# A change to a kernel

A Trainium2 kernel in raw Bass. Each change is traced through the code before it is run; then its result is given, and at the end why.

## The inputs

The reference program's inputs, by name, type and shape:

~~~text
x: float32 [8, 512, 256]
condB_tauraws: float32 [8]
cond_256: float32 [8, 64]
condB_bn2: float32 [8]
cond_1024: float32 [8, 256]
itok_B_0_2: int32 [8]
L0_cond_tau_ctx: float32 []
L0_cond_Wg: float32 [256, 512]
L0_cond_bg: float32 [256]
L0_cond_Wn1: float32 [64, 256]
L0_cond_bn1: float32 [64]
L0_cond_Wsoma: float32 [256, 256]
L0_cond_bsoma: float32 [256]
L0_cond_Wtemp: float32 [256, 256]
L0_cond_btemp: float32 [256]
L0_cond_Wout: float32 [256, 256]
L0_cond_gamma: float32 [256]
L0_cond_beta: float32 [256]
L1_cond_expert_wi: float32 [4, 256, 1024]
L1_cond_expert_wo: float32 [4, 1024, 256]
L1_cond_share_wi: float32 [3, 256, 1024]
L1_cond_share_wo: float32 [3, 1024, 256]
L1_cond_gate_vecs: float32 [3, 4]
L1_cond_gate_w1: float32 [1024, 256]
L1_cond_gate_w2: float32 [256, 4]
~~~

## The kernel

This version passes the check below. Parts that the changes do not touch are left out, as marked.

~~~python
from contextlib import ExitStack
import numpy as np
import concourse.bass as bass
from concourse import mybir
ALU = mybir.AluOpType
ACT = mybir.ActivationFunctionType
F32 = mybir.dt.float32
F32R = mybir.dt.float32r
I32 = mybir.dt.int32
AX_X = mybir.AxisListType.X
P = 128
B, T, E = 8, 512, 256
CT = E // P
D = 8
H1 = P // 2
F = 1024
NE = 4
NS = 3
TYPES = 3
KEPT = NS + NE
TILES = 4 * NE
FFNS = NS + 2
UF = F // 2
UT = UF // P
UNITS = FFNS * F // UF
# ... lines 26 to 28 left out
NU = 4
TT = T // P
LN_EPS = 1e-5
W_N1, W_N2, W_GATE, W_SOMA, W_TEMP, W_OUT, W_ALL = np.cumsum(
    [0, CT * P, P, 2 * CT * E, CT * E, CT * E, CT * E]).tolist()
W_PARTS = (slice(0, W_GATE), slice(W_GATE, W_SOMA), slice(W_SOMA, W_ALL))
(C_BG, C_BSOMA, C_BTEMP, C_GAMMA, C_BETA, C_BN1, C_BN2, C_BLEND, C_TAU, C_GV, C_ALL) = np.cumsum(
# ... lines 36 to 74 stand in the diff
AUX_BANKS = {"mod_hidden": (0,), "mod": (1,), "gate_hidden": (0,)}
GATING = {"gate_hidden", "gate_logits", "gate_exp", "gate_part", "gate_soft",
          "mix0", "mix1", "mix2", "mix3", "store"}
def later(count):
# ... lines 79 to 97 left out
def build(nc, x, w_ctx, params, types_row, types_all, shared_wi, shared_wo, expert_wi, expert_wo,
          gate_w1, gate_w2, out):
    mod_scratch = nc.dram_tensor("mod_scratch", [D, T], F32, kind="Internal").ap()
    split_wi = nc.dram_tensor("split_wi", [KEPT, 2, P, 2 * CT * UF], F32, kind="Internal").ap()
    split_wo = nc.dram_tensor("split_wo", [KEPT, 2, P, 2 * UT * E], F32, kind="Internal").ap()
    with ExitStack() as ctx:
        def sb(name, shape, dt=F32):
            return ctx.enter_context(nc.sbuf_tensor(name, shape, dt))
        def sem(name):
            return ctx.enter_context(nc.semaphore(name))
        def sems(name, n):
            return [sem(f"{name}{i}") for i in range(n)]
        raw_wi = sb("raw_wi", [P, 2, CT * UF])
        raw_wo = sb("raw_wo", [P, 2, UT * E])
        wi = sb("wi", [P, 2, 2, CT * UF], F32R)
        wo = sb("wo", [P, 2, 2, UT * E], F32R)
        ex = sb("ex", [P, 2, 2, CT * UF])
        hid_hi = sb("hid_hi", [P, NU, T], F32R)
        hid_lo = sb("hid_lo", [P, NU, T], F32R)
        wc_hi = sb("wc_hi", [P, W_ALL], F32R)
        wc_lo = sb("wc_lo", [P, W_ALL], F32R)
# ... lines 119 to 124 left out
        x2 = sb("x2", [P, 2, CT, T])
        x2_hi = sb("x2_hi", [P, 2, CT, T], F32R)
        x2_lo = sb("x2_lo", [P, 2, CT, T], F32R)
# ... lines 128 to 133 left out
        temporal = sb("temporal", [P, CT, T])
        soma = sb("soma", [P, CT, T])
        gates = sb("gates", [P, CT, T])
        trace = sb("trace", [P, CT, T])
# ... lines 138 to 140 left out
        mod = sb("mod", [D, T])
        modb = sb("modb", [P, 2, 2, T])
# ... lines 143 to 145 left out
        alpha = sb("alpha", [P, D + 1])
        blend_w = sb("blend_w", [P, CT, D])
# ... lines 148 to 168 left out
        ps_up = [ctx.enter_context(nc.psum_tensor(f"ps_up{i}", [P, T], F32)) for i in range(NU)]
        ps_down = [ctx.enter_context(nc.psum_tensor(f"ps_down{i}", [P, T], F32)) for i in range(CT)]
        ps_aux = [ctx.enter_context(nc.psum_tensor(f"ps_aux{i}", [P, T], F32)) for i in range(2)]
        par_loaded = sem("par_loaded")
        types_loaded = sem("types_loaded")
        wc_loaded = sems("wc_loaded", len(W_PARTS))
# ... lines 175 to 180 left out
        wc_hi_last = sem("wc_hi_last")
        wc_ready = sems("wc_ready", len(W_PARTS))
        wi_loaded = sems("wi_loaded", 2)
        wo_loaded = sems("wo_loaded", 2)
        wi_landed = sems("wi_landed", 2)
        wo_landed = sems("wo_landed", 2)
# ... lines 187 to 195 stand in the diff
        wo_ready = sem("wo_ready")
        up_done = sem("up_done")
        hid_hi_ready = sem("hid_hi_ready")
        hid_ready = sem("hid_ready")
# ... lines 200 to 202 left out
        aux_ready = sems("aux_ready", 2)
        aux_free = sems("aux_free", 2)
# ... lines 205 to 214 left out
        mod_ready = sem("mod_ready")
        mod_stored = sem("mod_stored")
        modb_loaded = sems("modb_loaded", 2)
        wgate_ready = sem("wgate_ready")
        gated_ready = sem("gated_ready")
        ema_in = sem("ema_in")
        ema_trace = sem("ema_trace")
        ema_sum = sem("ema_sum")
# ... lines 223 to 264 left out
        open_trace = sem("open_trace")
# ... lines 266 to 275 left out
        open_x1_hi = sem("open_x1_hi")
        open_soma1 = sem("open_soma1")
        open_x1_split = sem("open_x1_split")
# ... lines 279 to 289 left out
        def f32(ap):
            return ap.bitcast(F32)
        def y_at(i, parity):
            return 4 if i == 1 and parity else i
        wi_hi, wi_lo = wi[:, :, 0, :], wi[:, :, 1, :]
        wo_hi, wo_lo = wo[:, :, 0, :], wo[:, :, 1, :]
        select = gpart[0:D, :].rearrange("d (s p) -> d s p", s=OPEN_SPREAD)
        raw_wc = y[:, :, :, :].rearrange("p i c t -> p (i c t)")
# ... lines 298 to 302 left out
        def half(h):
# ... lines 304 to 306 left out
        def drive(eng, mixture, beside):
# ... lines 308 to 324 left out
            last = Period(None, B - 2, None, 0, [first.uses[m] + (B - 2) * uses[m] for m in range(2)])
# ... lines 326 to 330 left out
        def tile_of(j):
            return j // 4, (j % 4) // 2, j % 2
# ... lines 333 to 340 left out
        def _(sp):
            expert = {}
            def load_raw_wi(u):
                if u > 1:
                    sp.wait_ge(wi_ready, u - 1)
                sp.dma_start(raw_wi[:, u % 2, :], raw_source(shared_wi, expert_wi, u)).then_inc(wi_loaded[u % 2], 16)
            def load_raw_wo(u):
                if u > 1:
                    sp.wait_ge(wo_ready, u - 1)
                sp.dma_start(raw_wo[:, u % 2, :], raw_source(shared_wo, expert_wo, u)).then_inc(wo_loaded[u % 2], 16)
            def pick_expert(b):
                expert["now"] = sp.value_load(types_sb[0:1, b:b + 1], min_val=0, max_val=TYPES - 1)
            def raw_source(shared, experts, u):
                ffn, half = u // 2, u % 2
                if ffn < NS:
                    return shared[ffn, half]
                if (ffn, half) == (NS, 0) and shared is shared_wi:
                    pick_expert(0)
                e = expert["now"] + (ffn - NS)
                return experts[bass.ds(e, 1), half].rearrange("o p f -> (o p) f")
            def keep_wi(u):
                sp.wait_ge(wi_ready, u + 1)
                sp.dma_start(split_wi[u // 2, u % 2], f32(wi[:, u % 2, :, :]).rearrange("p s f -> p (s f)"))\
                    .then_inc(wi_kept[u % 2], 16)
            def keep_wo(u):
                sp.wait_ge(wo_ready, u + 1)
                sp.dma_start(split_wo[u // 2, u % 2], f32(wo[:, u % 2, :, :]).rearrange("p s f -> p (s f)"))\
                    .then_inc(wo_kept[u % 2], 16)
            def load_tile(j):
# ... lines 370 to 380 stand in the diff
                if ffn < NS:
                    if b == 1:
                        sp.wait_ge(kept[u % 2], 16 * (u // 2 + 1))
                    return of[ffn, half]
                if (ffn, half) == (NS, 0) and of is split_wi:
# ... lines 386 to 391 stand in the diff
            def load_wi(b, u):
                b, u, count, buf = unit_of(b, u)
                source = split_source(wi_kept, split_wi, b, u)
                sp.wait_ge(up_done, (count - 1) * UT)
                sp.dma_start(f32(wi[:, buf, :, :]).rearrange("p s f -> p (s f)"), source).then_inc(wi_landed[buf], 16)
            def load_wo(b, u):
                b, u, count, buf = unit_of(b, u)
                source = split_source(wo_kept, split_wo, b, u)
# ... lines 400 to 405 left out
            def mixture(b, k, parity, last):
                m = k // 4
                if b == 0:
# ... lines 409 to 411 left out
                    if k % 4 == 0 and m + 3 < UNITS:
# ... lines 413 to 427 left out
            def beside(step, k, p):
# ... lines 429 to 431 left out
                elif step == "mod":
                    sp.wait_ge(mod_ready, n + 1)
                    sp.dma_start(mod_scratch, mod[:, :]).then_inc(mod_stored, 16)
# ... lines 435 to 484 left out
        def _(pe):
# ... lines 486 to 598 left out
            def fill(place, bank=ps_down[0]):
                for _ in range(FILLERS[place]):
                    pe.matmul(bank[:, 0:P], ones[:, :], ones[:, :], start=True, stop=True)
            def next_x_terms(bank, w, m):
                pe.wait_ge(open_x1_split, 1)
# ... lines 604 to 608 left out
            def opening():
                pe.wait_ge(consts_ready, 1)
                fill("x")
                pe.wait_ge(wc_ready[0], 1)
# ... lines 613 to 616 left out
                pe.wait_ge(wc_ready[1], 1)
# ... lines 618 to 621 left out
                for m in range(CT):
                    if m == 1:
                        pe.wait_ge(modh_split, 1)
                        modulation(ps_up[1][:, :]).then_inc(open_mod, 1)
# ... lines 626 to 630 left out
                pe.wait_ge(mod_ready, 1)
                for d in range(OPEN_SPREAD):
                    pe.matmul(ps_up[d][:, :], select[:, d, :], mod[:, :], start=True, stop=True).then_inc(open_spread, 1)
                pe.wait_ge(wc_ready[2], 1)
                for m in range(CT):
                    for c in range(CT):
                        mm = context(ps_up[2 + m][:, :], W_SOMA + c * E, xg_hi[:, c, :], xg_lo[:, c, :], c == 0,
                                     c == CT - 1, m)
                    mm.then_inc(open_soma, 1)
                for d in range(D - 1):
                    for c in range(CT):
                        at = d * CT + c
                        pe.wait_ge(open_diag, at + 1)
                        pe.wait_ge(open_trace, at + 1)
# ... lines 645 to 650 stand in the diff
                        mm = context(ps_aux[m][:, :], W_TEMP + c * E, ct_hi[:, c, :], ct_lo[:, c, :], c == 0,
                                     c == CT - 1, m)
                    mm.then_inc(open_tgate, 1)
                next_x_terms(ps_aux[0], W_SOMA, 0).then_inc(open_x1_done, 1)
                fill("out")
                for h in range(2):
                    pe.wait_ge(open_sg_split, 3 + h)
                    for t in range(2):
                        for c in range(CT):
                            tok = slice((2 * h + t) * P, (2 * h + t + 1) * P)
                            at = slice(W_OUT + c * E, W_OUT + (c + 1) * E)
                            mm = product(ps_up[h][:, t * E:(t + 1) * E], xg_hi[:, c, tok], xg_lo[:, c, tok],
                                         wc_hi[:, at], wc_lo[:, at], c == 0, c == CT - 1)
                    mm.then_inc(open_out, 1)
                pe.wait_ge(ident_loaded, 16)
                for h in range(2):
                    if h == 0:
                        next_x_terms(ps_aux[1], W_SOMA, 1).then_inc(open_x1_done, 1)
                    else:
                        next_x_terms(ps_down[1], W_N1, 0).then_inc(open_x1_done, 1)
                        fill("normed1")
# ... lines 672 to 696 left out
        def _(act):
            def hi(out_ap, in_ap):
                return act.activation(out_ap, in_ap, ACT.Copy)
            def both(t):
                return t[:, :, :].rearrange("p c t -> p (c t)")
            def wi_round(u):
# ... lines 703 to 705 left out
                if 1 < u < 2 * NS + 2:
                    act.wait_ge(wi_kept[u % 2], 16 * (u // 2))
                hi(wi_hi[:, u % 2, :], raw_wi[:, u % 2, :]).then_inc(wi_hi_ready, 1)
            def wo_round(u):
                act.wait_ge(wo_loaded[u % 2], 16 * (u // 2 + 1))
                if u > 1:
                    act.wait_ge(down_done, (u - 1) * UT)
                if 1 < u < 2 * NS + 2:
                    act.wait_ge(wo_kept[u % 2], 16 * (u // 2))
# ... lines 715 to 721 stand in the diff
                    act.wait_ge(down_done, b * SLOTS + (k + 1 - NU))
                act.activation(hid_hi[:, k % NU, :], ps_up[k % NU][:, :], ACT.Relu).then_inc(hid_hi_ready, 1)
            def read_out(b, ffn, parity):
                act.wait_ge(down_done, b * SLOTS + (ffn + 1) * TPF)
                if later(b * 8):
                    act.wait_ge(mixed, (b - 1) * 8 + (2 * ffn + 2 if ffn else 0))
                if ffn == NS:
                    act.wait_ge(wa_ready, b + 1)
                for c in range(CT):
                    scale = wa_now[:, 0:1] if ffn == NS else 1.0
                    act.activation(y[:, y_at((ffn + 1) % (NS + 1), parity), c, :], ps_down[c][:, :], ACT.Copy, scale=scale)\
                        .then_inc(y_ready, 1)
            def mixture(b, k, parity, last):
                if k % TPF == 0 and k > 0:
                    read_out(b, k // TPF - 1, parity)
                if k + LAG < SLOTS:
                    relu(b, k + LAG)
                elif not last:
# ... lines 740 to 747 left out
            def beside(step, k, p):
                n, f = p.n, p.f
                if step in ("x_hi", "next_x_hi"):
                    m = n + (step == "next_x_hi")
                    act.wait_ge(x_loaded, m * 16 + 16)
                    hi(both(xg_hi), both(xt)).then_inc(x_hi_ready, 1)
                elif step in ("ctx_hi", "next_ctx_hi"):
                    m = n + (step == "next_ctx_hi")
                    act.wait_ge(ctx_ready, m * 2 + 2)
                    hi(both(ct_hi), both(ctxt)).then_inc(ctx_hi_ready, 1)
                elif step == "soma":
                    for c in range(CT):
                        act.wait_ge(aux_ready[c], p.aux[c]["soma"] + 1)
                        act.activation(soma[:, c, :], ps_aux[c][:, :], ACT.Gelu, bias=col(C_BSOMA, c))\
                            .then_inc(aux_free[c], 1)
                elif step == "mod_hidden":
                    act.wait_ge(aux_ready[0], p.aux[0]["mod_hidden"] + 1)
                    act.activation(modh[:, :], ps_aux[0][:, :], ACT.Gelu, bias=col(C_BN1)).then_inc(aux_free[0], 1)
                    act.wait_ge(aux_free[0], p.aux[0]["mod_hidden"] + 1)
                    hi(modh_hi[:, :], modh[:, :]).then_inc(modh_hi_ready, 1)
                elif step == "mod":
                    act.wait_ge(aux_ready[1], p.aux[1]["mod"] + 1)
# ... lines 770 to 776 stand in the diff
                        act.wait_ge(aux_ready[c], p.aux[c][step] + 1)
                        act.activation(gates[:, c, :], ps_aux[c][:, :], ACT.Sigmoid, bias=col(bias, c))\
                            .then_inc(aux_free[c], 1)
                elif step == "temp_hi":
                    act.wait_ge(ema_sum, (n - 1) * (2 * D) + 2 * D)
                    hi(both(ct_hi), both(temporal)).then_inc(temp_hi_ready, 1)
                elif step == "sg_hi":
                    act.wait_ge(sg_ready, (n - 1) * 2 + 2)
                    hi(both(xg_hi), both(gates)).then_inc(sg_hi_ready, 1)
                elif step == "ln_sqrt":
                    act.wait_ge(meanvar_ready, n)
                    act.activation(std[:, :], meanvar[:, :, 1], ACT.Sqrt, bias=eps[:, :]).then_inc(std_ready, 1)
                elif step == "turn":
                    if later((n - 1) * 16):
                        act.wait_ge(out_stored, (n - 1) * 16)
                    for c in range(CT):
                        act.wait_ge(aux_ready[c], p.aux[c]["turn"] + 1)
                        act.activation(x2[:, p.n_parity, c, :], ps_aux[c][:, :], ACT.Identity, bias=col(C_BETA, c),
                                       scale=col(C_GAMMA, c)).then_inc(aux_free[c], 1)
                elif step == "x2_hi":
                    act.wait_ge(x2_ready, n * 2 + 2)
                    hi(both(x2_hi[:, p.n_parity, :, :]), both(x2[:, p.n_parity, :, :])).then_inc(x2_hi_ready, 1)
                elif step == "gate_exp":
                    act.wait_ge(gate_max, f + 1)
                    act.activation(gsig[:, :], logits[:, :], ACT.Sigmoid, bias=gmax[:, :]).then_inc(gate_sig, 1)
            def fetch_table(function):
                act.activation(warmth[:, :], eps[:, :], function).then_inc(warm, 1)
            def opening():
                act.wait_ge(par_loaded, 16)
                act.activation(alpha[:, :], par[:, C_TAU:C_TAU + D + 1], ACT.Exp).then_inc(alpha_exp, 1)
                act.wait_ge(consts_ready, 1)
                for c in range(CT):
                    act.activation(blend_w[:, c, :], par[:, C_BLEND + c * D:C_BLEND + (c + 1) * D], ACT.Exp,
                                   bias=soft[:, c:c + 1], accum_out=soft[:, 2 + c:3 + c]).then_inc(alpha_exp, 1)
                for t in range(TYPES):
                    act.activation(pairs[:, t, :], par[:, C_GV + t * NE:C_GV + (t + 1) * NE], ACT.Exp,
                                   bias=soft[:, 4 + t:5 + t], scale=10.0, accum_out=soft[:, 7 + t:8 + t])\
                        .then_inc(alpha_exp, 1)
                act.wait_ge(x_loaded, 16)
                hi(both(xg_hi), both(xt)).then_inc(x_hi_ready, 1)
# ... lines 817 to 857 left out
                for c in range(CT):
# ... lines 859 to 862 left out
                    for h in range(2):
                        act.wait_ge(open_sg, 2 * c + h + 1)
                        hi(xg_hi[:, c, half(h)], gates[:, c, half(h)]).then_inc(open_sg_hi, 1)
                act.wait_ge(warm, 3)
                fetch_table(ACT.Sqrt)
                def x2_round(h):
                    act.wait_ge(x2_ready, h + 1)
                    hi(x2_hi[:, 0, :, half(h)], x2[:, 0, :, half(h)]).then_inc(open_x2_hi, 1)
# ... lines 871 to 879 left out
                act.activation(modh[:, :], ps_down[1][:, :], ACT.Gelu, bias=col(C_BN1)).then_inc(open_modh, 1)
                act.wait_ge(open_modh, 2)
                hi(modh_hi[:, :], modh[:, :]).then_inc(modh_hi_ready, 1)
                for c in range(CT):
                    act.activation(soma[:, c, :], ps_aux[c][:, :], ACT.Gelu, bias=col(C_BSOMA, c)).then_inc(open_soma1, 1)
            opening()
# ... lines 886 to 890 left out
            for i in MIX_ORDER:
                act.activation(final_gates[:, i * P:(i + 1) * P], ident[:, :], ACT.Copy, scale=g[:, i:i + 1])\
                    .then_inc(final_diag, 1)
        @block.vector
        def _(dve):
            def lo(out_ap, in_ap, hi_ap):
                return dve.tensor_tensor(out_ap, in_ap, f32(hi_ap), ALU.subtract)
            def both(t):
                return t[:, :, :].rearrange("p c t -> p (c t)")
            def relu_lo(b, k):
# ... lines 901 to 906 stand in the diff
                for c in tiles:
                    dve.scalar_tensor_tensor(y[:, 0, c, tokens], ps_down[c][:, tokens], wa_now[:, 1:2], y[:, 0, c, tokens],
                                             ALU.mult, ALU.add).then_inc(done, 1)
# ... lines 910 to 913 left out
            def shared_gate_part(b, parity):
                dve.wait_ge(y_ready, b * 8 + 6)
                for i, q in enumerate((2, 3, 4, 5, 6, 7)):
                    first = y[:, y_at(q // 2, parity), q % 2, 0:1]
                    if i == 0:
                        last = dve.tensor_scalar(gpart[:, :], gw1[:, q, :], first, None, ALU.mult)
                    else:
                        dve.wait_ge(gate_part, b * 8 + i)
                        last = dve.scalar_tensor_tensor(gpart[:, :], gw1[:, q, :], first, gpart[:, :], ALU.mult, ALU.add)
                    last.then_inc(gate_part, 1)
            def mixture(b, k, parity, last):
                if k == 0 and b > 0:
                    add_expert_b(b - 1, slice(0, T), experts_ready)
                if k + LAG < SLOTS:
# ... lines 928 to 934 stand in the diff
            def mix(f, parity, i):
                at = MIX_ORDER.index(i)
                if at == 0:
                    dve.wait_ge(gate_soft, f * 6 + 6)
                for c in range(CT):
                    if at:
                        dve.wait_ge(mixed, f * 8 + (2 * at - 1 + c))
                    dve.scalar_tensor_tensor(x2[:, parity, c, :], y[:, y_at(i, parity), c, :], g[:, i:i + 1], x2[:, parity, c, :],
                                             ALU.mult, ALU.add).then_inc(mixed, 1)
            def final_mix(parity):
                dve.wait_ge(gate_soft, (B - 1) * 6 + 6)
                dve.wait_ge(experts_ready, B * 2)
                for at, i in enumerate(MIX_ORDER):
                    for c, tokens in ((0, slice(0, T)), (1, slice(0, FINAL_OWN))):
                        if at:
                            dve.wait_ge(mixed, (B - 1) * 8 + (2 * at - 1 + c))
                        dve.scalar_tensor_tensor(x2[:, parity, c, tokens], y[:, y_at(i, parity), c, tokens], g[:, i:i + 1],
                                                 x2[:, parity, c, tokens], ALU.mult, ALU.add).then_inc(mixed, 1)
# ... lines 953 to 958 stand in the diff
                    m = n + (step == "next_x_lo")
                    dve.wait_ge(x_hi_ready, m + 1)
                    lo(both(xg_lo), both(xt), both(xg_hi)).then_inc(x_ready, 1)
                elif step in ("ctx_scan", "next_ctx_scan"):
                    m = n + (step == "next_ctx_scan")
                    dve.wait_ge(x_loaded, m * 16 + 16)
                    for c in range(CT):
                        dve.tensor_tensor_scan(ctxt[:, c, :], alpha[:, D:D + 1].broadcast_to([P, T]), xt[:, c, :], 0.0,
                                               ALU.mult, ALU.add).then_inc(ctx_ready, 1)
                elif step in ("ctx_lo", "next_ctx_lo"):
                    m = n + (step == "next_ctx_lo")
                    dve.wait_ge(ctx_hi_ready, m + 1)
                    lo(both(ct_lo), both(ctxt), both(ct_hi)).then_inc(ctx_split, 1)
                elif step == "mod_hidden_lo":
                    dve.wait_ge(modh_hi_ready, n + 1)
                    lo(modh_lo[:, :], modh[:, :], modh_hi[:, :]).then_inc(modh_split, 1)
                elif step == "gated":
                    for c in range(CT):
                        dve.wait_ge(aux_free[c], p.aux[c]["wgate"] + 1)
                        dve.tensor_tensor(gates[:, c, :], gates[:, c, :], xt[:, c, :], ALU.mult).then_inc(gated_ready, 1)
                elif step.startswith("ema_in"):
                    d = int(step[-1])
                    if d == 0:
                        dve.wait_ge(gated_ready, n * 2 + 2)
                    if d % 2 == 0:
                        dve.wait_ge(modb_loaded[d // 2 % 2], (n - 1) * 32 + 16 * (d // 4 + 1))
# ... lines 985 to 1008 stand in the diff
                elif step == "sg":
                    for c in range(CT):
                        dve.wait_ge(aux_free[c], p.aux[c]["tgate"] + 1)
                        dve.tensor_tensor(gates[:, c, :], gates[:, c, :], soma[:, c, :], ALU.mult).then_inc(sg_ready, 1)
                elif step == "sg_lo":
                    dve.wait_ge(sg_hi_ready, n)
                    lo(both(xg_lo), both(gates), both(xg_hi)).then_inc(sg_split, 1)
                elif step == "ln_stats":
# ... lines 1017 to 1021 left out
                    for t in range(TT):
                        last = dve.bn_aggr(meanvar[:, t, :], stats[:, t, :])
                    last.then_inc(meanvar_ready, 1)
                elif step == "ln_norm":
# ... lines 1026 to 1028 left out
                    for t in range(TT):
                        last = dve.tensor_scalar(normed[:, t, :], ps_aux[t // 2][:, (t % 2) * E:(t % 2 + 1) * E],
                                                 meanvar[:, t, 0:1], rstd[:, t:t + 1], ALU.subtract, ALU.mult)
                        if t % 2 == 1:
                            last.then_inc(aux_free[t // 2], 1)
                    dve.wait_ge(aux_free[1], p.aux[1]["out"] + 1)
                    dve.nop().then_inc(normed_ready, 1)
                elif step == "x2":
                    for c in range(CT):
                        dve.wait_ge(aux_free[c], p.aux[c]["turn"] + 1)
                        dve.tensor_tensor(x2[:, p.n_parity, c, :], x2[:, p.n_parity, c, :], xt[:, c, :], ALU.add)\
                            .then_inc(x2_ready, 1)
                elif step == "x2_lo":
                    dve.wait_ge(x2_hi_ready, n)
                    lo(both(x2_lo[:, p.n_parity, :, :]), both(x2[:, p.n_parity, :, :]),
                       both(x2_hi[:, p.n_parity, :, :])).then_inc(x2_split, 1)
# ... lines 1045 to 1115 left out
            def expert_weights():
                dve.wait_ge(types_loaded, 32)
                step(dve.tensor_copy(types_f[:, :], types_b[:, :]))
                dve.wait_ge(alpha_exp, 1 + CT + TYPES)
                step(dve.reciprocal(soft[:, 10:13], soft[:, 7:10]))
                sync()
                for t in range(TYPES):
                    for s in range(2):
                        step(dve.tensor_scalar(pairs_s[:, 2 * t + s:2 * t + s + 1], pairs[:, t, t + s:t + s + 1],
                                               soft[:, 10 + t:11 + t], None, ALU.mult))
                    step(dve.tensor_scalar(picks[:, t, :], types_f[:, :], float(t), None, ALU.is_equal))
                sync()
                for t in range(TYPES):
                    for s in range(2):
                        if t == 0:
                            step(dve.tensor_scalar(wab[:, s, :], picks[:, t, :], pairs_s[:, s:s + 1], None, ALU.mult))
                        else:
                            step(dve.scalar_tensor_tensor(wab[:, s, :], picks[:, t, :], pairs_s[:, 2 * t + s:2 * t + s + 1],
                                                          wab[:, s, :], ALU.mult, ALU.add))
                    sync()
# ... lines 1136 to 1153 left out
            def open_norm_in(h):
                dve.wait_ge(open_out, h + 1)
                for t in range(2):
                    dve.bn_stats(stats[:, 2 * h + t, :], ps_up[h][:, t * E:(t + 1) * E]).then_inc(open_stats, 1)
                for t in range(2):
                    dve.wait_ge(open_stats, 2 * h + t + 1)
                    last = dve.bn_aggr(meanvar[:, 2 * h + t, :], stats[:, 2 * h + t, :])
                last.then_inc(open_meanvar, 1)
            def open_norm_out(h):
# ... lines 1163 to 1166 left out
                for t in range(2):
                    at = 2 * h + t
                    last = dve.tensor_scalar(normed[:, at, :], ps_up[h][:, t * E:(t + 1) * E], meanvar[:, at, 0:1],
                                             rstd[:, at:at + 1], ALU.subtract, ALU.mult)
                last.then_inc(open_normed, 1)
            def open_residual(h):
                dve.wait_ge(open_base, CT)
                dve.wait_ge(open_turn, h + 1)
                for c in range(CT):
                    last = dve.scalar_tensor_tensor(x2[:, 0, c, half(h)], ps_up[2 + h][:, c * HALF:(c + 1) * HALF],
                                                    col(C_GAMMA, c), x2[:, 0, c, half(h)], ALU.mult, ALU.add)
                last.then_inc(x2_ready, 1)
            def open_x2_lo(h):
                dve.wait_ge(open_x2_hi, h + 1)
                return lo(x2_lo[:, 0, :, half(h)], x2[:, 0, :, half(h)], x2_hi[:, 0, :, half(h)])
            def opening():
                maxima_and_decays()
                dve.wait_ge(x_loaded, 16)
                for c in range(CT):
                    dve.tensor_tensor_scan(ctxt[:, c, :], alpha[:, D:D + 1].broadcast_to([P, T]), xt[:, c, :], 0.0,
                                           ALU.mult, ALU.add).then_inc(ctx_ready, 1)
                dve.wait_ge(x_hi_ready, 1)
                lo(both(xg_lo), both(xt), both(xg_hi)).then_inc(x_ready, 1)
                dve.wait_ge(wc_hi_ready, 1)
                lo(wc_lo[:, 0:W_N2], raw_wc[:, 0:W_N2], wc_hi[:, 0:W_N2])
                at = slice(W_N2, W_N2 + P)
                lo(wc_hi[H1:P, at], raw_wc[H1:P, at], wc_hi[H1:P, at]).then_inc(wc_ready[0], 1)
                dve.wait_ge(wc_hi_ready, 2)
                lo(wc_lo[:, W_PARTS[1]], raw_wc[:, W_PARTS[1]], wc_hi[:, W_PARTS[1]]).then_inc(wc_ready[1], 1)
                dve.wait_ge(ctx_hi_ready, 1)
                lo(both(ct_lo), both(ctxt), both(ct_hi)).then_inc(ctx_split, 1)
                dve.wait_ge(modh_hi_ready, 1)
# ... lines 1199 to 1210 stand in the diff
                dve.wait_ge(gated_ready, CT)
                open_input(0)
                for d in range(D):
                    if d + 1 < D:
                        open_input(d + 1)
                    open_scan(d)
                total = open_traces[(D - 1) % len(open_traces)]
                for c in range(CT):
                    dve.wait_ge(open_trace, (D - 1) * CT + c + 1)
                    dve.wait_ge(open_sum, (D - 2) * CT + c + 1)
                    dve.wait_ge(blend_ready, CT)
                    dve.scalar_tensor_tensor(total[:, c, :], total[:, c, :], blend_w[:, c, D - 1:D], ps_down[c][:, :],
                                             ALU.mult, ALU.add).then_inc(open_temp, 1)
# ... lines 1224 to 1229 stand in the diff
                        dve.tensor_tensor(gates[:, c, half(h)], gates[:, c, half(h)], soma[:, c, half(h)], ALU.mult)\
                            .then_inc(open_sg, 1)
# ... lines 1232 to 1237 stand in the diff
                open_norm_out(1)
                open_residual(0)
# ... lines 1240 to 1250 stand in the diff
            for _ in way:
# ... lines 1252 to 1289 stand in the diff
    import concourse.bacc as bacc
    from concourse.bass_utils import run_bass_kernel_spmd
    a = {k: np.asarray(v) for k, v in inputs.items()}
# ... lines 1293 to 1340 left out
~~~

## The check

Each version is built for the chip and then run in the instruction-level simulator with its race detector on. The run must end, and the outputs must be finite and agree with the reference within bounds. A version can fail by a data race, a semaphore race, a deadlock, NaN or inf, wrong values, a read of memory that it has not written, or a refusal by the build. The simulator fills memory that was never written with NaN and refuses most reads of bytes that still belong to an earlier tile.

## Change 1, to the kernel above

~~~diff
--- before.py
+++ after.py
@@ -36,39 +36,44 @@
     [0, CT, CT, CT, CT, CT, 1, 1, CT * D, D + 1, TYPES * NE]).tolist()
 PLAN_TENSOR = {
     0.5: ["mod_hidden"], 1.5: ["soma"], 2.5: ["mod", "gate_hidden"], 4.5: ["wgate"],
-    24.5: ["tgate"], 27.5: ["out"], 31.5: ["turn"],
+    25.5: ["tgate"], 28.5: ["out"], 32: ["turn"],
 }
 PLAN_SCALAR = {
     1: ["mod_hidden"], 2: ["soma"], 3: ["mod"], 4: ["gate_exp"], 5: ["wgate"],
-    23.5: ["temp_hi"], 25: ["tgate"], 26: ["sg_hi"], 29: ["ln_sqrt"], 32.5: ["turn"], 34: ["x2_hi"],
+    24.5: ["temp_hi"], 26: ["tgate"], 27: ["sg_hi"], 29.5: ["ln_sqrt"], 33: ["turn"], 34.5: ["x2_hi"],
     36: ["next_x_hi"], 38.5: ["next_ctx_hi"],
 }
 PLAN_VECTOR = {
     0.5: ["gate_part"], 1.5: ["mod_hidden_lo"], 3.5: ["gate_logits"],
     4.5: ["gate_soft", "mix1", "mix2"], 5.5: ["mix3"], 6: ["gated"], 6.5: ["mix0"],
-    24: ["temp_lo"], 25.5: ["sg"], 26: ["sg_lo"], 28.5: ["ln_stats"], 29.5: ["ln_norm"], 33: ["x2"], 34.5: ["x2_lo"],
+    24.5: ["temp_lo"], 26.5: ["sg"], 27: ["sg_lo"], 29: ["ln_stats"], 30: ["ln_norm"], 33.5: ["x2"], 35: ["x2_lo"],
     36.5: ["next_x_lo"], 37: ["next_ctx_scan"], 39: ["next_ctx_lo"],
 }
 for _d in range(D):
     PLAN_VECTOR[7.5 + 2 * _d] = [f"ema_in{_d}"]
     PLAN_VECTOR[8.5 + 2 * _d] = [f"ema_out{_d}"]
 PLAN_SYNC = {
-    3: ["mod"], 4: ["modb0", "modb1"], 8: ["store"], 10: ["modb2"], 14: ["modb3"], 33: ["next_x"],
+    3: ["mod"], 4: ["modb0", "modb1"], 8: ["store"], 10: ["modb2"], 14: ["modb3"], 34: ["next_x"],
 }
 PLANS = {"sync": PLAN_SYNC, "tensor": PLAN_TENSOR, "scalar": PLAN_SCALAR, "vector": PLAN_VECTOR, "gpsimd": {}}
 def from_slot(plan, first, head):
     return {**head, **{k: names for k, names in plan.items() if k >= first}}
 FIRST_PLANS = {
-    "sync": from_slot(PLAN_SYNC, 8, {4: ["mod"], 5: ["modb0", "modb1"]}),
-    "tensor": from_slot(PLAN_TENSOR, 8, {3.5: ["mod"], 4.5: ["wgate"]}),
-    "scalar": from_slot(PLAN_SCALAR, 8, {0.5: ["x_hi"], 1.5: ["ctx_hi"], 4: ["mod"], 5: ["wgate"]}),
-    "vector": from_slot(PLAN_VECTOR, 7.5, {0.5: ["ctx_scan", "mod_hidden_lo", "x_lo"], 2: ["ctx_lo"],
-                                           6: ["gated"]}),
+    "sync": from_slot(PLAN_SYNC, 8, {2: ["mod"], 3: ["modb0", "modb1"]}),
+    "tensor": {1.5: ["mod"], 3.5: ["wgate"], 26: ["tgate"], 29: ["out"], 32.5: ["turn"]},
+    "scalar": {0.5: ["x_hi"], 1.5: ["ctx_hi"], 2: ["mod"], 4: ["wgate"], 25: ["temp_hi"], 26.5: ["tgate"], 27.5: ["sg_hi"],
+               30: ["ln_sqrt"], 33.5: ["turn"], 35: ["x2_hi"], 36.5: ["next_x_hi"], 39: ["next_ctx_hi"]},
+    "vector": {0.5: ["mod_hidden_lo", "ctx_scan", "x_lo"], 2: ["ctx_lo"], 4.5: ["gated"],
+               25: ["temp_lo"], 27: ["sg"], 27.5: ["sg_lo"], 29.5: ["ln_stats"], 30.5: ["ln_norm"], 34: ["x2"], 35.5: ["x2_lo"],
+               37: ["next_x_lo"], 37.5: ["next_ctx_scan"], 39.5: ["next_ctx_lo"]},
     "gpsimd": {},
 }
-FILLERS = {"x": 10, "out": 3, "normed1": 2, "x2": 7, "gate": 5, "mix": 20}
+for _d in range(D):
+    FIRST_PLANS["vector"][5.5 + 2.5 * _d] = [f"ema_in{_d}"]
+    FIRST_PLANS["vector"][6.5 + 2.5 * _d] = [f"ema_out{_d}"]
+FILLERS = {"x": 20, "temp": 20, "out": 3, "normed1": 2, "x2": 7, "gate": 5, "mix": 20}
 OPEN_SPREAD = 2
-GATE_PART_SLOT = 33
+GATE_PART_SLOT = 31
 MIX_ORDER = (1, 2, 3, 0)
 HALF = T // 2
 FINAL_OWN = P
@@ -187,9 +192,11 @@
         wi_kept = sems("wi_kept", 2)
         wo_kept = sems("wo_kept", 2)
         ex_loaded = sems("ex_loaded", 2)
+        ex_copied = sems("ex_copied", 2)
+        ex_minus = sem("ex_minus")
         ex_hi_ready = sem("ex_hi_ready")
-        ex_lo_ready = sem("ex_lo_ready")
         ex_kept = sems("ex_kept", 2)
+        ex_added = sems("ex_added", 2)
         wi_hi_ready = sem("wi_hi_ready")
         wo_hi_ready = sem("wo_hi_ready")
         wi_ready = sem("wi_ready")
@@ -370,11 +377,12 @@
                 e, of_wo, half = tile_of(j)
                 if j > 1:
                     sp.wait_ge(ex_kept[j % 2], 16 * (j // 2))
+                    sp.wait_ge(ex_added[j % 2], 16 * (j // 2))
                 sp.dma_start(ex[:, j % 2, 1, :], (expert_wo if of_wo else expert_wi)[e, half]).then_inc(ex_loaded[j % 2], 16)
             def keep_tile(j):
                 e, of_wo, half = tile_of(j)
-                sp.wait_ge(ex_lo_ready, j + 1)
-                sp.dma_start((split_wo if of_wo else split_wi)[NS + e, half], ex[:, j % 2, :, :].rearrange("p s f -> p (s f)"))\
+                sp.wait_ge(ex_hi_ready, j + 1)
+                sp.dma_start((split_wo if of_wo else split_wi)[NS + e, half][:, 0:CT * UF], ex[:, j % 2, 1, :])\
                     .then_inc(ex_kept[j % 2], 16)
             def split_source(kept, of, b, u):
                 ffn, half = u // 2, u % 2
@@ -386,6 +394,7 @@
                     if b == 1:
                         for parity in range(2):
                             sp.wait_ge(ex_kept[parity], 16 * (TILES // 2))
+                            sp.wait_ge(ex_added[parity], 16 * (TILES // 2))
                     pick_expert(b)
                 e = expert["now"] + ffn
                 return of[bass.ds(e, 1), half].rearrange("o p f -> (o p) f")
@@ -645,6 +654,7 @@
                         pe.matmul(ps_down[c][:, :], diag[:, at * P:(at + 1) * P],
                                   open_traces[d % len(open_traces)][:, c, :], start=(d == 0), stop=(d == D - 2))\
                             .then_inc(open_sum, 1)
+                fill("temp", ps_up[0])
                 for m in range(CT):
                     for c in range(CT):
                         pe.wait_ge(open_temp_split, c + 1)
@@ -715,7 +725,9 @@
                 hi(wo_hi[:, u % 2, :], raw_wo[:, u % 2, :]).then_inc(wo_hi_ready, 1)
             def tile_round(j):
                 act.wait_ge(ex_loaded[j % 2], 16 * (j // 2 + 1))
-                hi(ex[:, j % 2, 0, :].bitcast(F32R), ex[:, j % 2, 1, :]).then_inc(ex_hi_ready, 1)
+                act.activation(ex[:, j % 2, 0, :].bitcast(F32R), ex[:, j % 2, 1, :], ACT.Copy, scale=-1.0).then_inc(ex_minus, 1)
+                act.wait_ge(ex_minus, j + 1)
+                hi(ex[:, j % 2, 1, :].bitcast(F32R), ex[:, j % 2, 1, :]).then_inc(ex_hi_ready, 1)
             def relu(b, k):
                 act.wait_ge(up_done, b * SLOTS + (k + 1))
                 if later(b * SLOTS + (k + 1 - NU)):
@@ -770,7 +782,7 @@
                     act.activation(mod[:, :], ps_aux[1][0:D, :], ACT.Sigmoid, bias=par[0:D, C_BN2:C_BN2 + 1])\
                         .then_inc(aux_free[1], 1)
                     act.wait_ge(aux_free[1], p.aux[1]["mod"] + 1)
-                    act.nop().then_inc(mod_ready, 1)
+                    act.activation(mod[:, :], mod[:, :], ACT.Copy, bias=0.5).then_inc(mod_ready, 1)
                 elif step in ("wgate", "tgate"):
                     bias = {"wgate": C_BG, "tgate": C_BTEMP}[step]
                     for c in range(CT):
@@ -901,6 +913,12 @@
                 dve.wait_ge(hid_hi_ready, b * SLOTS + (k + 1))
                 dve.scalar_tensor_tensor(hid_lo[:, k % NU, :], ps_up[k % NU][:, :], 0.0, f32(hid_hi[:, k % NU, :]),
                                          ALU.max, ALU.subtract).then_inc(hid_ready, 1)
+            def wi_rest(u):
+                dve.wait_ge(wi_hi_ready, u + 1)
+                lo(wi_lo[:, u % 2, :], raw_wi[:, u % 2, :], wi_hi[:, u % 2, :]).then_inc(wi_ready, 1)
+            def wo_rest(u):
+                dve.wait_ge(wo_hi_ready, u + 1)
+                lo(wo_lo[:, u % 2, :], raw_wo[:, u % 2, :], wo_hi[:, u % 2, :]).then_inc(wo_ready, 1)
             def add_expert_b(b, tokens, done, tiles=range(CT)):
                 dve.wait_ge(down_done, b * SLOTS + SLOTS)
                 dve.wait_ge(y_ready, b * 8 + 8)
@@ -928,7 +946,13 @@
                     relu_lo(b, k + LAG)
                 elif not last:
                     relu_lo(b + 1, k + LAG - SLOTS)
-                if k == 0:
+                if b == 0 and k % 4 == 1 and (k + 3) // 4 < UNITS:
+                    wo_rest((k + 3) // 4)
+                if b == 0 and k % 4 == 3 and (k + 5) // 4 < UNITS:
+                    wi_rest((k + 5) // 4)
+                if b == 0 and k == 26:
+                    expert_weights()
+                if k == (26 if b == 0 else 0):
                     pick_weights(b)
                 if k == GATE_PART_SLOT:
                     shared_gate_part(b, parity)
@@ -953,6 +977,13 @@
                 dve.wait_ge(final_sum, 1)
                 dve.tensor_tensor(x2[:, parity, 1, FINAL_OWN:T], ps_aux[1][:, FINAL_OWN:T], x2[:, parity, 1, FINAL_OWN:T],
                                   ALU.add).then_inc(final_added, 1)
+            def trace_of(d):
+                return trace if d else temporal
+            def ema_scan(n, d, c):
+                dve.wait_ge(ema_in, (n - 1) * (2 * D) + (2 * d + 1 + c))
+                scan = dve.tensor_tensor_scan(trace_of(d)[:, c, :], alpha[:, d:d + 1].broadcast_to([P, T]), trace_of(d)[:, c, :],
+                                              0.0, ALU.mult, ALU.add)
+                scan.then_inc(ema_trace if d else ema_sum, 1)
             def beside(step, k, p):
                 n, f = p.n, p.f
                 if step in ("x_lo", "next_x_lo"):
@@ -985,24 +1016,16 @@
                     for c in range(CT):
                         if d:
                             dve.wait_ge(ema_sum, (n - 1) * (2 * D) + (2 * d - 1 + c))
-                        dve.scalar_tensor_tensor(trace[:, c, :], modb[:, d // 2 % 2, d % 2, :], 0.5, gates[:, c, :],
-                                                 ALU.add, ALU.mult).then_inc(ema_in, 1)
-                    dve.wait_ge(ema_in, (n - 1) * (2 * D) + (2 * d + 1))
-                    dve.tensor_tensor_scan(trace[:, 0, :], alpha[:, d:d + 1].broadcast_to([P, T]), trace[:, 0, :], 0.0,
-                                           ALU.mult, ALU.add).then_inc(ema_trace, 1)
+                        dve.scalar_tensor_tensor(trace_of(d)[:, c, :], modb[:, d // 2 % 2, d % 2, :], blend_w[:, c, d:d + 1],
+                                                 gates[:, c, :], ALU.mult, ALU.mult).then_inc(ema_in, 1)
+                    ema_scan(n, d, 0)
                 elif step.startswith("ema_out"):
                     d = int(step[-1])
-                    dve.wait_ge(ema_in, (n - 1) * (2 * D) + (2 * d + 2))
-                    dve.tensor_tensor_scan(trace[:, 1, :], alpha[:, d:d + 1].broadcast_to([P, T]), trace[:, 1, :], 0.0,
-                                           ALU.mult, ALU.add).then_inc(ema_trace, 1)
-                    for c in range(CT):
-                        dve.wait_ge(ema_trace, (n - 1) * (2 * D) + (2 * d + 1 + c))
-                        if d == 0:
-                            last = dve.tensor_scalar(temporal[:, c, :], trace[:, c, :], blend_w[:, c, 0:1], None, ALU.mult)
-                        else:
-                            last = dve.scalar_tensor_tensor(temporal[:, c, :], trace[:, c, :], blend_w[:, c, d:d + 1],
-                                                            temporal[:, c, :], ALU.mult, ALU.add)
-                        last.then_inc(ema_sum, 1)
+                    ema_scan(n, d, 1)
+                    if d:
+                        for c in range(CT):
+                            dve.wait_ge(ema_trace, (n - 1) * (2 * D - 2) + (2 * d - 1 + c))
+                            dve.tensor_tensor(temporal[:, c, :], trace[:, c, :], temporal[:, c, :], ALU.add).then_inc(ema_sum, 1)
                 elif step == "temp_lo":
                     dve.wait_ge(temp_hi_ready, n)
                     lo(both(ct_lo), both(temporal), both(ct_hi)).then_inc(temp_split, 1)
@@ -1199,12 +1222,13 @@
                 lo(modh_lo[:, :], modh[:, :], modh_hi[:, :]).then_inc(modh_split, 1)
                 dve.wait_ge(wc_loaded[2], 16)
                 dve.tensor_copy(wc_hi[:, W_PARTS[2]], raw_wc[:, W_PARTS[2]]).then_inc(wc_hi_last, 1)
+                dve.wait_ge(wc_hi_last, 1)
+                lo(wc_lo[:, W_PARTS[2]], raw_wc[:, W_PARTS[2]], wc_hi[:, W_PARTS[2]]).then_inc(wc_ready[2], 1)
                 dve.wait_ge(ident_loaded, 16)
                 for d in range(OPEN_SPREAD):
                     dve.tensor_scalar(select[:, d, :], ones[0:D, :], ident[0:D, d:d + 1], None, ALU.mult)\
                         .then_inc(open_select, 1)
                 blend_weights()
-                expert_weights()
                 for c in range(CT):
                     dve.wait_ge(open_wsig, c + 1)
                     dve.tensor_tensor(gates[:, c, :], gates[:, c, :], xt[:, c, :], ALU.mult).then_inc(gated_ready, 1)
@@ -1224,6 +1248,8 @@
                 for c in range(CT):
                     dve.wait_ge(open_temp_hi, c + 1)
                     lo(ct_lo[:, c, :], total[:, c, :], ct_hi[:, c, :]).then_inc(open_temp_split, 1)
+                dve.wait_ge(open_x1_hi, 1)
+                lo(x2_lo[:, 1, :, :], y[:, 1, :, :], x2_hi[:, 1, :, :]).then_inc(open_x1_split, 1)
                 for c in range(CT):
                     for h in range(2):
                         dve.wait_ge(open_tsig, 2 * c + h + 1)
@@ -1232,6 +1258,7 @@
                     for h in range(2):
                         dve.wait_ge(open_sg_hi, 2 * c + h + 1)
                         lo(xg_lo[:, c, half(h)], gates[:, c, half(h)], xg_hi[:, c, half(h)]).then_inc(open_sg_split, 1)
+                wi_rest(0)
                 open_norm_in(0)
                 open_norm_out(0)
                 open_norm_in(1)
@@ -1240,11 +1267,13 @@
                 open_residual(1)
                 open_x2_lo(0).then_inc(open_x2_split, 1)
                 open_x2_lo(1).then_inc(x2_split, 1)
+                wo_rest(0)
                 dve.wait_ge(gw1_loaded, 16)
                 dve.wait_ge(gw2_loaded, 16)
             opening()
             relu_lo(0, 0)
             relu_lo(0, 1)
+            wi_rest(1)
             way = drive("vector", mixture, beside)
             next(way)
             add_expert_b(B - 1, slice(0, 1), first_token)
@@ -1252,38 +1281,24 @@
                 pass
         @block.gpsimd
         def _(pool):
-            def wi_rest(u):
-                pool.wait_ge(wi_hi_ready, u + 1)
-                pool.tensor_tensor(wi_lo[:, u % 2, :], raw_wi[:, u % 2, :], f32(wi_hi[:, u % 2, :]), ALU.subtract)\
-                    .then_inc(wi_ready, 1)
-            def wo_rest(u):
-                pool.wait_ge(wo_hi_ready, u + 1)
-                pool.tensor_tensor(wo_lo[:, u % 2, :], raw_wo[:, u % 2, :], f32(wo_hi[:, u % 2, :]), ALU.subtract)\
-                    .then_inc(wo_ready, 1)
+            def copy_tile(j):
+                e, of_wo, half = tile_of(j)
+                pool.dma_start((split_wo if of_wo else split_wi)[NS + e, half][:, CT * UF:2 * CT * UF],
+                               (expert_wo if of_wo else expert_wi)[e, half]).then_inc(ex_copied[j % 2], 16)
             def tile_rest(j):
-                pool.wait_ge(ex_hi_ready, j + 1)
-                pool.tensor_tensor(ex[:, j % 2, 1, :].bitcast(F32R), ex[:, j % 2, 1, :], ex[:, j % 2, 0, :], ALU.subtract)\
-                    .then_inc(ex_lo_ready, 1)
+                e, of_wo, half = tile_of(j)
+                pool.wait_ge(ex_copied[j % 2], 16 * (j // 2 + 1))
+                if j + 2 < TILES:
+                    copy_tile(j + 2)
+                pool.wait_ge(ex_minus, j + 1)
+                pool.dma_start((split_wo if of_wo else split_wi)[NS + e, half][:, CT * UF:2 * CT * UF], ex[:, j % 2, 0, :],
+                               accum_op=ALU.add).then_inc(ex_added[j % 2], 16)
             def mixture(b, k, parity, last):
-                m = k // 4
-                if b == 0 and k % 4 == 0 and m + 1 < UNITS:
-                    wo_rest(m + 1)
-                if b == 0 and k % 4 == 2 and m + 2 < UNITS:
-                    wi_rest(m + 2)
                 if (j := tile_at(b, k, 7)) is not None:
                     tile_rest(j)
-            def opening():
-                pool.wait_ge(wc_hi_last, 1)
-                pool.tensor_tensor(wc_lo[:, W_PARTS[2]], raw_wc[:, W_PARTS[2]], f32(wc_hi[:, W_PARTS[2]]), ALU.subtract)\
-                    .then_inc(wc_ready[2], 1)
-                pool.wait_ge(open_trace, D * CT)
-                pool.wait_ge(open_x1_hi, 1)
-                pool.tensor_tensor(x2_lo[:, 1, :, :], y[:, 1, :, :], f32(x2_hi[:, 1, :, :]), ALU.subtract)\
-                    .then_inc(open_x1_split, 1)
-                wi_rest(0)
-                wo_rest(0)
-                wi_rest(1)
-            opening()
+            pool.wait_ge(open_trace, D * CT)
+            copy_tile(0)
+            copy_tile(1)
             for _ in drive("gpsimd", mixture, None):
                 pass
 def kernel(**inputs):
~~~

### Trace

1. Hunks in order.
- Plans: the late steps shift by 0.5 to 1 slot, the first period gets explicit tables, FILLERS gain "temp", and GATE_PART_SLOT goes from 33 to 31.
- Semaphores: `ex_copied`, `ex_minus` and `ex_added` are new; `ex_lo_ready` goes.
- SP: `load_tile`, `keep_tile` and `split_source` change around `ex`, `split_wi` and `split_wo`.
- PE: `fill("temp", ps_up[0])`.
- ACT: `tile_round` writes -hi, then hi in place; "mod" adds 0.5 in `mod`.
- DVE: takes over `wi_rest`/`wo_rest`, `expert_weights` moves to k=26, the EMA is rewritten over `temporal` and `trace`, and the opening gains the `wc_lo` and `x2_lo` residues.
- Pool: keeps only `copy_tile` and an accumulating DMA.

2. Expert split, values. ACT writes `ex[:, j % 2, 0, :]` with `scale=-1.0`, so it holds -round(raw). It waits `ex_minus, j + 1`, then rounds half 1 in place. The wait puts the read of half 1 before its overwrite. SP stores half 1 into columns 0:1024. Pool copies raw into columns 1024:2048 and adds -hi, giving raw - hi. CT*UF = 2*512 = 1024 and UT*E = 4*256 = 1024, so one shape serves both weights. Is the accumulate legal? It is issued from `pool`, both sides are F32, and nothing casts; the Trainium skill's DMA page ties accumulate to the GpSimd queue. Legal.

3. Can the add overtake the copy? The same page says that DMAs on one queue are not ordered and an accumulate needs the earlier DMA's full count. `pool.wait_ge(ex_copied[j % 2], 16 * (j // 2 + 1))` stands before it: j=0 needs 16 on [0], j=1 needs 16 on [1], j=7 needs 64 on [1], j=15 needs 128 on [1]. `copy_tile(j + 2)` follows that wait, so one copy at a time is in flight per semaphore and no count mixes two copies. The last copy issued is 15, at j=13. For `ex_added`, add j+2 needs `ex_minus` j+3, hence load j+2, which waited `ex_added[j % 2], 16 * (j // 2 + 1)`. Closed.

4. Is `ex` reused early? `load_tile(2)` needs `ex_kept[0]` 16 and `ex_added[0]` 16, so both halves have been read. ACT rewrites half 0 only after that load lands. The batch-1 expert read waits 16*8 = 128 on both parities of both semaphores, and each add follows its copy. SP's store and Pool's DMAs touch disjoint columns. Is there a cycle? Pool's add depends on its copy and on `ex_minus`, which depends on load j and, through it, add j-2. This runs backwards only.

5. Do `wi_rest`/`wo_rest` on DVE still cover every unit? UNITS = 10. wi: 0 in the opening, 1 after `relu_lo(0, 1)`, then k=3 gives 2, k=7 gives 3, and k=31 gives 9. wo: 0 in the opening, k=1 gives 1, k=5 gives 2, k=33 gives 9, and k=37 gives 10, which is refused. Each index appears once and in order, so the waits `u + 1` match. Operands are SBUF, and `lo` is the same subtract.

6. Can DVE block on something that needs it later? `wo_rest(m+1)` at k=4m+1 needs ACT's `wo_round(m+1)`, which waits `down_done` 4m; those tiles used `relu_lo` up to 4m-1, already issued. The next down tile, 4m+4, needs the residue, after `relu_lo` 4m+3. `wi_rest(m+2)` at k=4m+3 serves up tile 4m+8, while DVE has only asked for 4m+5. No cycle in the loop. Overwriting `wi_lo` is guarded through ACT's rounds; the printed `wo_round` waits `down_done` and `wo_kept`.

7. In the opening, `wi_rest(0)` stands before `open_norm_in(0)`, and `open_x1_hi` is awaited before the soma product. Each needs ACT to have issued `wi_round(0)` and the x1 rounding before ACT waits on later DVE work. Those ACT calls lie in omitted lines. PE takes `next_x_terms(ps_aux[0], ...)` before the out matmuls, which fits an early x1 rounding. Nothing printed contradicts the order; a residual risk stays.

8. `wc_lo` part 2: DVE's own copy increments `wc_hi_last`, DVE waits 1, then subtracts and increments `wc_ready[2]`. PE awaits that semaphore before soma. The explicit wait matters, because the skill's VectorE page says the DRAIN does not make a same-engine read-after-write safe. It is present.

9. EMA counts for one n. d=0 multiplies straight into `temporal`; its two scans raise `ema_sum` by 2. For d of 1 to 7, two scans raise `ema_trace` (14 = 2*D-2 per n) and two adds raise `ema_sum` (total 16). Waits: d=1 add c=0 needs `ema_trace` 1, c=1 needs 2; d=7 needs 13 and 14. `ema_in` d=2 needs `ema_sum` 3 and 4, the adds of d=1 that read `trace`. At d=1 the same wait, 1 and 2, finishes the `temporal` scans before the add reads them. At n=2 the offsets are 16, 14 and 16, and match. `temp_hi` still waits 16.

10. Is scaling before the scan the same value? The scan is linear from 0.0 and blend is constant per partition, so yes. The lost +0.5 is restored by `act.activation(mod[:, :], mod[:, :], ACT.Copy, bias=0.5)`, after a wait on the sigmoid's `aux_free[1]`, and SP stores only after `mod_ready`. The opening's own input code is not in the diff, and this change sits in `beside`, so no double addition appears there.

11. Does d=0 writing `temporal` earlier collide with readers? `temp_lo` waited `temp_hi_ready`, so ACT's read is over before DVE's next write. For n=1, even if `open_traces` includes it, DVE has waited `open_sum` and `open_temp_hi`. Closed for ACT's and PE's reads.

12. `fill("temp", ps_up[0])`: the bank held the spread modulation read by `open_input(0)`. PE has waited `open_trace` up to 14, i.e. scans 0 to 6, and `open_input(7)` precedes `open_scan(6)`. The bank is idle, and `open_out` later restarts it.

13. `expert_weights` at k=26 runs before `pick_weights(0)` in the same branch order. ACT's `read_out` of ffn 3 comes at k=32 and waits `wa_ready`, so the consumer follows. Whether its small buffers alias anything is in omitted lines; no printed use does.

14. Plans: first-period tgate runs 25 (temp_hi, temp_lo), 26, 26.5, 27, 27.5, 29, then 29.5, 30, 30.5, 32.5, 33.5, 34, 35, 35.5: producers never come later than consumers. ema_in7 at 23 and ema_out7 at 24 precede 25. modb2 at 10 and modb3 at 14 precede ema_in4 at 15.5 and ema_in6 at 20.5. Tensor order is kept, so bank use counts hold. Slot 31 needs `y_ready` 6 of the batch, produced by the read-out at k=24.

15. Weighing: no fault is found in printed lines. The riskiest new access is the accumulating DMA into `split_wi`/`split_wo`; `pool.wait_ge(ex_copied[j % 2], ...)` closes it before, and SP's wait of 128 on `ex_added` closes it after. The leftover risk is a deadlock in the opening if the omitted ACT order is late. The forecast is a pass.

Verdict before the run: it passes the check (chance of passing: 80 in 100).

### Result

The version passed the check.

## Why change 1 passed

A near version failed with a semaphore race:

~~~text
SemaphoreRace: Pool (I-10242) waits for semaphore $129 ex_copied0 >= 16, which can be met by Pool (I-10238) (incremented it to 16) and also by Pool (I-10240) (incremented it to 32): on hardware the wait may pass after either.
~~~

From that version to this one:

~~~diff
--- before.py
+++ after.py
@@ -1288,7 +1288,7 @@
             def tile_rest(j):
                 e, of_wo, half = tile_of(j)
+                pool.wait_ge(ex_copied[j % 2], 16 * (j // 2 + 1))
                 if j + 2 < TILES:
                     copy_tile(j + 2)
-                pool.wait_ge(ex_copied[j % 2], 16 * (j // 2 + 1))
                 pool.wait_ge(ex_minus, j + 1)
                 pool.dma_start((split_wo if of_wo else split_wi)[NS + e, half][:, CT * UF:2 * CT * UF], ex[:, j % 2, 0, :],
~~~

The change is most fragile where Pool adds the negated rounded tile onto bytes that its own plain DMA has just written. Both DMAs target columns `CT * UF:2 * CT * UF` of the same slice. The order rests on `pool.wait_ge(ex_copied[j % 2], 16 * (j // 2 + 1))`, which stands before `copy_tile(j + 2)`. At j=0 the count of 16 on `ex_copied[0]` can therefore come only from copy 0. Copy 2 is issued after that wait, so each semaphore has one copy in flight.

The near version issued `copy_tile(j + 2)` first. Copies 0 and 2 then shared `ex_copied0`. The message names them by their counts: I-10238 raises it to 16, I-10240 to 32, and the wait for 16 (I-10242) can be met after either.

The deciding rule comes from the message and agrees with the Trainium skill's DMA page. Engines finish independently, so early completions of a second DMA on one semaphore can fill the count before the first has landed. On a chip the add could then meet a copy that is still writing, and a write landing between its read and its write would be lost (not run).

After the add, `split_source` waits for 128 on both parities of `ex_added` before batch 1 reads the experts.

The trace in hindsight. The forecast was right. Step 3 decided it: it saw that `copy_tile(j + 2)` follows the wait, and its values 16, 64 and 128 for j=0, 7 and 15 recount correctly, as does the last copy at j=13. That is the order which the near version reverses.



Step 7 left an opening deadlock open because the order of `wi_round(0)` and of the x1 rounding on ACT is in omitted lines; the pass settles that doubt for the simulator. Step 6 relied on `LAG`, step 12 on what `open_input` reads, and step 13 on possible aliases, all left out.

To carry over. When a plain DMA is followed by an accumulating DMA on the same bytes, and later copies reuse its semaphore, check that the wait for one copy stands before the next copy on that semaphore is issued, or that the next copy is otherwise ordered after the increments which that wait counts.
